# A change to a kernel

A Trainium2 kernel in Tile for eight cores. Each change is traced through the code before it is run; then its result is given, and at the end why.

## The inputs

From the reference program:

~~~python
kernel_name = 'mk_conv_seq_d2_conv_nchw256_258f44'
~~~

The reference program's inputs, by name, type and shape, before any split over the cores:

~~~text
x: bfloat16 [4, 256, 64, 64]
L0_conv_theta_w: bfloat16 [128, 256]
L0_conv_theta_b: bfloat16 [128]
L0_conv_phi_w: bfloat16 [128, 256]
L0_conv_phi_b: bfloat16 [128]
L0_conv_g_w: bfloat16 [128, 256]
L0_conv_g_b: bfloat16 [128]
L0_conv_w_w: bfloat16 [256, 128]
L0_conv_w_b: bfloat16 [256]
L0_conv_gamma: bfloat16 [256]
L0_conv_beta: bfloat16 [256]
L1_conv_theta_w: bfloat16 [32, 256]
L1_conv_theta_b: bfloat16 [32]
L1_conv_phi_w: bfloat16 [32, 256]
L1_conv_phi_b: bfloat16 [32]
L1_conv_g_w: bfloat16 [128, 256]
L1_conv_g_b: bfloat16 [128]
L1_conv_out_w: bfloat16 [256, 128]
L1_conv_out_b: bfloat16 [256]
L1_conv_gamma: bfloat16 [1]
~~~

## The kernel

This version passes the check below.

~~~python
from concourse import mybir
import concourse.bass as bass
from concourse.libnrt import logical_to_physical_core_id, PhysicalAddress, get_dma_mask_from_physical
AF = mybir.ActivationFunctionType
ALU = mybir.AluOpType
AX = mybir.AxisListType
BF = mybir.dt.bfloat16
F32 = mybir.dt.float32
NCH = 8
CW = 256
HALF = 2048.0
FULL = 4096.0
SHIFT = 45.0
def input_shard_spec():
    return {"x": (("core_a", "core_b"), None, "hbm", None)}
def _route(arm, dst_rank):
    r = arm.logical % 8
    base = arm.logical - r
    node = base + dst_rank
    dst = PhysicalAddress.from_phys(logical_to_physical_core_id(node % 128, node // 128, trn_type="TRN2"))
    mask = get_dma_mask_from_physical(arm.pa.phys, dst.phys)
    return dst, mask
def kernel(tc, ins, outs):
    nc = tc.nc
    with tc.sbuf_pool(name="sb", bufs=1) as pool, tc.psum_pool(name="ps", bufs=1) as pp:
        with tc.manual_schedule():
            _body(tc, nc, ins, outs, pool, pp)
def _body(tc, nc, ins, outs, pool, pp):
    out = outs[0]
    def T(shape, dt, name):
        return pool.tile(shape, dt, name=name)
    turn = {}
    def P(tag, shape, dt=F32):
        base, n, step = {"E": (0, 4, 1), "S": (0, 2, 2), "C": (4, 2, 1), "D": (6, 2, 1), "X": (0, 4, 1)}[tag]
        i = turn.get(tag, 0)
        turn[tag] = i + 1
        off = (base + (i % n) * step) * 2048
        return pp.tile(shape, dt, offset=off, bufs=1, name="ps_" + tag)
    def B(bank, shape, dt=F32):
        return pp.tile(shape, dt, offset=bank * 2048, bufs=1, name=f"ps_{bank}")
    V, A, G_, PE, SP = nc.vector, nc.scalar, nc.gpsimd, nc.tensor, nc.sync
    xx = T([128, 2, 2048], BF, "xx")
    xin = ins["x"][0].rearrange("(k p) a b -> p k (a b)", p=128)
    A.dma_start(out=xx[:, :, 256:512], in_=xin[:, :, 256:512])
    for lo, hi in ((0, 256), (512, 1024), (1024, 1536), (1536, 2048)):
        SP.dma_start(out=xx[:, :, lo:hi], in_=xin[:, :, lo:hi])
    wnat = T([128, 3, 256], BF, "wnat")
    for i, nm in enumerate(["phi", "g", "theta"]):
        SP.dma_start(out=wnat[:, i, :], in_=ins[f"L0_conv_{nm}_w"][:, :])
    wonat = T([128, 2, 128], BF, "wonat")
    SP.dma_start(out=wonat[:], in_=ins["L0_conv_w_w"].rearrange("(h p) i -> p h i", p=128))
    g1nat = T([128, 256], BF, "g1nat")
    SP.dma_start(out=g1nat[:], in_=ins["L1_conv_g_w"][:, :])
    ownat = T([128, 2, 128], BF, "ownat")
    SP.dma_start(out=ownat[:], in_=ins["L1_conv_out_w"].rearrange("(h p) i -> p h i", p=128))
    pid = SP.partition_id()
    A.preload_act_table_set("natural_log_exp_and_others")
    rowb = T([1, 2, 128], BF, "rowb")
    A.dma_start(out=rowb[:, 0, :], in_=ins["L0_conv_phi_b"].rearrange("(o c) -> o c", o=1))
    A.dma_start(out=rowb[:, 1, :], in_=ins["L0_conv_g_b"].rearrange("(o c) -> o c", o=1))
    ident = T([128, 128], BF, "ident")
    idf = T([128, 128], BF, "idf")
    V.memset(idf[:], 0.0)
    G_.affine_select(out=ident[:], in_=idf[:], compare_op=ALU.not_equal, fill=1.0, base=0,
                     pattern=[[-1, 128]], channel_multiplier=1)
    epsc = T([128, 1], F32, "epsc")
    V.memset(epsc[:], 1e-5)
    rowf = T([1, 2, 128], F32, "rowf")
    V.memset(rowf[:], 0.0)
    shf = T([128, 1], F32, "shf")
    V.memset(shf[:], -SHIFT)
    XT = T([128, 16, 257], BF, "XT")
    V.memset(XT[:, :, 256:257], 1.0)
    ones = T([128, 1], F32, "ones")
    V.memset(ones[:], 1.0)
    w1nat = T([96, 2, 256], BF, "w1nat")
    G_.memset(w1nat[:], 0.0)
    colb = T([128, 9], BF, "colb")
    tb1 = T([128, 1], BF, "tb1")
    G_.memset(tb1[:], 0.0)
    for i, nm in enumerate(["theta", "phi"]):
        for e in range(2):
            G_.dma_start(out=w1nat[64 * e:64 * e + 32, i, :], in_=ins[f"L1_conv_{nm}_w"][:, :])
    G_.dma_start(out=colb[:, 0:1], in_=ins["L0_conv_theta_b"].rearrange("(c o) -> c o", o=1))
    G_.dma_start(out=colb[:, 1:3], in_=ins["L0_conv_gamma"].rearrange("(h c) -> c h", h=2), allow_slow_non_contiguous=True)
    G_.dma_start(out=colb[:, 8:9], in_=ins["L1_conv_gamma"].rearrange("(o c) -> o c", o=1).broadcast_to([128, 1]))
    G_.dma_start(out=colb[:, 3:5], in_=ins["L0_conv_beta"].rearrange("(h c) -> c h", h=2), allow_slow_non_contiguous=True)
    G_.dma_start(out=colb[:, 5:6], in_=ins["L1_conv_g_b"].rearrange("(c o) -> c o", o=1))
    G_.dma_start(out=colb[:, 6:8], in_=ins["L1_conv_out_b"].rearrange("(h c) -> c h", h=2), allow_slow_non_contiguous=True)
    G_.dma_start(out=tb1[0:32, :], in_=ins["L1_conv_theta_b"].rearrange("(c o) -> c o", o=1))
    G_.dma_start(out=tb1[64:96, :], in_=ins["L1_conv_theta_b"].rearrange("(c o) -> c o", o=1))
    colf = T([128, 9], F32, "colf")
    tb1f = T([128, 1], F32, "tb1f")
    gT = T([128, 4, 132], BF, "gT")
    NM = T([128, 2, 97], BF, "NM")
    gamf = colf[:, 8:9]
    G_.tensor_scalar(rowf[:, 0, :], rowb[:, 0, :], HALF, None, ALU.mult)
    G_.memset(gT[:, :, 128:132], 1.0)
    G_.tensor_copy(colf[:], colb[:])
    G_.tensor_copy(tb1f[:], tb1[:])
    kt_rx = T([128, 128], BF, "kt_rx")
    st_rx = T([128, 8, 4], F32, "st_rx")
    phi_rx = T([96, 512], BF, "phi_rx")
    g_rx = T([128, 4, 132], BF, "g_rx")
    ok_rx = T([128, 8, 1], F32, "ok_rx")
    orx = [T([128, 8, 2, CW], BF, f"orx{k}") for k in range(NCH)]
    orx2 = [T([128, 8, 2, CW], BF, f"orx2_{k}") for k in range(NCH)]
    shared = [kt_rx, st_rx, phi_rx, g_rx, ok_rx] + orx + orx2
    with tc.collective(replica_groups=[list(range(8))], shared_outs=[s[:] for s in shared], sems=6 + 2 * NCH) as cc:
        def pair_send(dst_ap, src_ap, sem):
            for arm in tc.SwitchCoreId([mybir.EngineType.Pool], n=256):
                dst, mask = _route(arm, (arm.logical % 8) ^ 1)
                cc.remote_dma(dst_ap, src_ap, remote_sem=cc.sems[sem], pid=dst.pnc, routing_id=dst.rid,
                              dma_engine_mask=mask)
                cc.wait_inc(cc.sems[sem], bin(mask).count("1"), acquire=[dst_ap])
        def ctile(shape, dt=F32):
            return P("C", shape, dt)
        def dtile(shape, dt=F32):
            return P("D", shape, dt)
        def stile(shape, dt=F32):
            return P("S", shape, dt)
        def etile(shape, dt=F32):
            return P("E", shape, dt)
        wu = dtile([128, 128], BF)
        for _ in range(16):
            PE.transpose(wu[:], ident[:], ident[:])
        WT = T([128, 2, 384], BF, "WT")
        WoT = T([128, 256], BF, "WoT")
        outT = T([128, 256], BF, "outT")
        W1T = T([128, 2, 320], BF, "W1T")
        GG = []
        def xpose(q):
            ta = P("X", [128, 3, 256], BF)
            tb = P("X", [128, 1, 256], BF)
            for i in range(4):
                for k in range(2):
                    nt = q * 4 + i
                    dst = ta[:, i, k * 128:(k + 1) * 128] if i < 3 else tb[:, 0, k * 128:(k + 1) * 128]
                    PE.transpose(dst, xx[:, k, nt * 128:(nt + 1) * 128], ident[:])
            V.tensor_copy(XT[:, q * 4:q * 4 + 3, 0:256], ta[:])
            A.activation(out=XT[:, q * 4 + 3:q * 4 + 4, 0:256], in_=tb[:], func=AF.Copy)
        def gram(q):
            if q == 0:
                GG.append(ctile([128, 512]))
                GG.append(ctile([128, 512]))
            for i in range(4):
                nt = q * 4 + i
                PE.matmul(GG[0][:, 0:257], lhsT=XT[:, nt, 0:128], rhs=XT[:, nt, :], start=(nt == 0), stop=(nt == 15))
                PE.matmul(GG[1][:, 0:129], lhsT=XT[:, nt, 128:256], rhs=XT[:, nt, 128:257], start=(nt == 0), stop=(nt == 15))
        xpose(0)
        xpose(1)
        gram(0)
        xpose(2)
        gram(1)
        xpose(3)
        for k in range(2):
            wp = dtile([128, 3, 128], BF)
            for i in range(3):
                PE.transpose(wp[:, i, :], wnat[:, i, k * 128:(k + 1) * 128], ident[:])
            A.activation(out=WT[:, k, :], in_=wp[:].rearrange("p a b -> p (a b)"), func=AF.Copy)
        gram(2)
        wp = dtile([128, 2, 128], BF)
        for h in range(2):
            PE.transpose(wp[:, h, :], wonat[:, h, :], ident[:])
        A.activation(out=WoT[:], in_=wp[:].rearrange("p a b -> p (a b)"), func=AF.Copy)
        gram(3)
        G = T([128, 257], BF, "G")
        Gb = T([128, 257], BF, "Gb")
        G10 = T([128, 128], BF, "G10")
        A.activation(out=Gb[:, 128:257], in_=GG[1][:, 0:129], func=AF.Copy)
        V.tensor_copy(G[:], GG[0][:, 0:257])
        th0 = T([128, 2048], BF, "th0")
        thps = {}
        def theta0(q, ks=(0, 1)):
            if 0 in ks:
                thps[q] = etile([128, 512])
            tp = thps[q]
            for k in ks:
                PE.matmul(tp[:], lhsT=WT[:, k, 256:384], rhs=xx[:, k, q * 512:(q + 1) * 512], start=(k == 0), stop=(k == 1))
        def theta0_evac(q):
            A.activation(out=th0[:, q * 512:(q + 1) * 512], in_=thps[q][:], func=AF.Copy)
        scol = [G[:, 256:257], Gb[:, 256:257]]
        gblk = [[G[:, 0:128], G10[:]], [G[:, 128:256], Gb[:, 128:256]]]
        theta0(0)
        gtr = dtile([128, 128], BF)
        PE.transpose(gtr[:], G[:, 128:256], ident[:])
        A.activation(out=G10[:], in_=gtr[:], func=AF.Copy)
        theta0_evac(0)
        U = T([128, 2, 128], BF, "U")
        Uth = T([128, 2, 128], BF, "Uth")
        Up = dtile([128, 2, 128])
        def u_mm(dst, m, k, col):
            PE.matmul(dst[:, m, :], lhsT=gblk[m][k], rhs=WT[:, k, col:col + 128], start=(k == 0), stop=(k == 1))
        vps = ctile([1, 256])
        for k in range(2):
            PE.matmul(vps[:], lhsT=scol[k], rhs=WT[:, k, 0:256], start=(k == 0), stop=(k == 1))
        u_mm(Up, 1, 0, 0)
        u_mm(Up, 1, 1, 0)
        u_mm(Up, 0, 0, 0)
        u_mm(Up, 0, 1, 0)
        v2 = T([1, 256], BF, "v2")
        V.tensor_tensor(v2[:], vps[:], rowf[:].rearrange("p a b -> p (a b)"), ALU.add)
        A.activation(out=U[:], in_=Up[:], func=AF.Copy)
        theta0(1)
        theta0_evac(1)
        ktp = ctile([128, 128])
        for k in range(2):
            PE.matmul(ktp[:], lhsT=WT[:, k, 128:256], rhs=U[:, k, :], start=(k == 0), stop=False)
        PE.matmul(ktp[:], lhsT=rowb[:, 1, :], rhs=v2[:, 0:128], start=False, stop=False)
        PE.matmul(ktp[:], lhsT=v2[:, 128:256], rhs=rowb[:, 0, :], start=False, stop=True)
        KT = T([128, 128], BF, "KT")
        V.tensor_scalar(KT[:], ktp[:], 1.0 / FULL, None, ALU.mult)
        pair_send(kt_rx[:], KT[:], 0)
        vtp = ctile([1, 128])
        for k in range(2):
            PE.matmul(vtp[:], lhsT=scol[k], rhs=WT[:, k, 256:384], start=(k == 0), stop=(k == 1))
        Ut = dtile([128, 2, 128])
        for m in range(2):
            for k in range(2):
                u_mm(Ut, m, k, 256)
        A.activation(out=Uth[:], in_=Ut[:], func=AF.Copy)
        vtn = T([1, 128], BF, "vtn")
        vth = T([1, 128], BF, "vth")
        V.tensor_scalar(vtn[:], vtp[:], -1.0 / HALF, None, ALU.mult)
        V.tensor_copy(vth[:], vtp[:])
        mps = ctile([128, 1])
        for k in range(2):
            PE.matmul(mps[:], lhsT=WT[:, k, 256:384], rhs=scol[k], start=(k == 0), stop=(k == 1))
        muc = T([128, 1], BF, "muc")
        V.scalar_tensor_tensor(muc[:], mps[:], 1.0 / HALF, colf[:, 0:1], ALU.mult, ALU.add)
        Pps = dtile([128, 256])
        PE.matmul(Pps[:], lhsT=KT[:], rhs=WoT[:], start=True, stop=False)
        theta0(2)
        theta0_evac(2)
        theta0(3)
        theta0_evac(3)
        ttp = ctile([128, 128])
        for k in range(2):
            PE.matmul(ttp[:], lhsT=WT[:, k, 256:384], rhs=Uth[:, k, :], start=(k == 0), stop=False)
        PE.matmul(ttp[:], lhsT=vth[:], rhs=vtn[:], start=False, stop=True)
        Tc = T([128, 128], BF, "Tc")
        V.tensor_scalar(Tc[:], ttp[:], 1.0 / (8.0 * HALF), None, ALU.mult)
        def w1(k):
            wp = ctile([128, 320], BF)
            for i in range(2):
                PE.transpose(wp[:, i * 224:i * 224 + 96], w1nat[:, i, k * 128:(k + 1) * 128], ident[0:96, 0:96])
            PE.transpose(wp[:, 96:224], g1nat[:, k * 128:(k + 1) * 128], ident[:])
            V.tensor_copy(W1T[:, k, :], wp[:])
        w1(0)
        w1(1)
        phps = []
        gps = {}
        def phi_first(q):
            phps.append(etile([128, 512]))
            for k in range(2):
                PE.matmul(phps[q][0:96, :], lhsT=W1T[:, k, 224:320], rhs=xx[:, k, q * 512:(q + 1) * 512], start=(k == 0), stop=False)
        def g_first(q, bank):
            gps[q] = B(bank, [128, 512])
            for k in range(2):
                PE.matmul(gps[q][:], lhsT=W1T[:, k, 96:224], rhs=xx[:, k, q * 512:(q + 1) * 512], start=(k == 0), stop=False)
        phi_first(0)
        PE.matmul(Pps[:], lhsT=kt_rx[:], rhs=WoT[:], start=False, stop=True)
        Pb = T([128, 256], BF, "Pb")
        V.tensor_copy(Pb[:], Pps[:])
        PTps = dtile([128, 2, 128])
        for h in range(2):
            PE.matmul(PTps[:, h, :], lhsT=WoT[:, h * 128:(h + 1) * 128], rhs=KT[:], start=True, stop=False)
            PE.matmul(PTps[:, h, :], lhsT=WoT[:, h * 128:(h + 1) * 128], rhs=kt_rx[:], start=False, stop=True)
        PT = T([128, 2, 128], BF, "PT")
        A.activation(out=PT[:], in_=PTps[:], func=AF.Copy)
        phi_first(1)
        mub = ctile([128, 4])
        for h in range(2):
            PE.matmul(mub[:, h:h + 1], lhsT=Pb[:, h * 128:(h + 1) * 128], rhs=muc[:], start=True, stop=True)
            PE.matmul(mub[:, 2 + h:3 + h], lhsT=Pb[:, h * 128:(h + 1) * 128], rhs=colb[:, 0:1], start=True, stop=True)
        tpp = dtile([128, 2, 128])
        for h in range(2):
            PE.matmul(tpp[:, h, :], lhsT=Pb[:, h * 128:(h + 1) * 128], rhs=Tc[:], start=True, stop=True)
        phi_first(2)
        stat = T([128, 4], F32, "stat")
        mub_s = T([128, 2], F32, "mub_s")
        ptbs = T([128, 2], F32, "ptbs")
        A.activation(out=mub_s[:], in_=mub[:, 0:2], func=AF.Square, scale=0.3535533905932738)
        A.activation(out=stat[:, 2:4], in_=mub[:, 0:2], func=AF.Copy, scale=0.125)
        A.activation(out=ptbs[:], in_=mub[:, 2:4], func=AF.Copy)
        scr = T([128, 128], BF, "scr")
        qc = T([128, 2], F32, "qc")
        for h in range(2):
            V.scalar_tensor_tensor(scr[:], tpp[:, h, :], 1.0, PT[:, h, :], ALU.mult, ALU.mult, accum_out=qc[:, h:h + 1])
        V.tensor_tensor(stat[:, 0:2], qc[:], mub_s[:], ALU.add)
        inc = cc.remote_dma_broadcast_einops(st_rx[:], stat[:], remote_sem=cc.sems[1], repeat="R p f -> S p R f")
        cc.wait_inc(cc.sems[1], inc, acquire=[st_rx[:]])
        wp = B(7, [128, 2, 128], BF)
        for h in range(2):
            PE.transpose(wp[:, h, :], ownat[:, h, :], ident[:])
        phi_first(3)
        g_first(0, 4)
        g_first(1, 5)
        g_first(2, 6)
        bs = T([128, 4], F32, "bs")
        V.tensor_reduce(bs[:], st_rx[:].rearrange("p r f -> p f r"), axis=AX.X, op=ALU.add)
        nms = T([128, 2], F32, "nms")
        V.scalar_tensor_tensor(nms[:], bs[:, 2:4], -1.0, bs[:, 2:4], ALU.mult, ALU.mult)
        var = T([128, 2], F32, "var")
        for h in range(2):
            V.tensor_scalar(var[:, h:h + 1], bs[:, h:h + 1], nms[:, h:h + 1], 0.0, ALU.add, ALU.max)
        lnv = T([128, 2], F32, "lnv")
        rstd = T([128, 2], F32, "rstd")
        A.activation(out=lnv[:], in_=var[:], func=AF.Ln, bias=epsc[:])
        A.activation(out=rstd[:], in_=lnv[:], func=AF.Exp, scale=-0.5)
        A.activation(out=outT[:], in_=wp[:].rearrange("p a b -> p (a b)"), func=AF.Copy, scale=gamf)
        PTs = T([128, 2, 128], BF, "PTs")
        for h in range(2):
            V.tensor_scalar(PTs[:, h, :], PT[:, h, :], rstd[:, h:h + 1], colf[:, 1 + h:2 + h], ALU.mult, ALU.mult)
        dco = T([128, 2], F32, "dco")
        scl = T([128, 2], F32, "scl")
        dcb = T([128, 2], BF, "dcb")
        G_.tensor_tensor(scl[:], rstd[:], colf[:, 1:3], ALU.mult)
        G_.tensor_tensor(dco[:], ptbs[:], bs[:, 2:4], ALU.subtract)
        G_.tensor_tensor(dco[:], dco[:], scl[:], ALU.mult)
        G_.tensor_tensor(dco[:], dco[:], colf[:, 3:5], ALU.add)
        G_.tensor_copy(dcb[:], dco[:])
        Qp = B(7, [128, 320])
        Qa = T([128, 320], BF, "Qa")
        for h in range(2):
            PE.matmul(Qp[:, 224:320], lhsT=PTs[:, h, :], rhs=W1T[:, h, 224:320], start=(h == 0), stop=(h == 1))
        for h in range(2):
            PE.matmul(Qp[:, 0:224], lhsT=PTs[:, h, :], rhs=W1T[:, h, 0:224], start=(h == 0), stop=(h == 1))
        V.tensor_copy(Qa[:, 224:320], Qp[:, 224:320])
        V.tensor_copy(Qa[:, 0:224], Qp[:, 0:224])
        phi = T([96, 512], BF, "phi")
        pev = [T([128, 512], BF, f"pev{i}") for i in range(5)]
        pev4 = pev[4]
        pmx = [T([128, 256], BF, f"pmx{i}") for i in range(5)]
        def pool_psum(dst, src):
            V.tensor_reduce(dst.rearrange("p (y x) -> p y x", y=4),
                            src.rearrange("p (y dy x dx) -> p y x dy dx", y=4, dy=2, dx=2), axis=AX.XY, op=ALU.max)
        def phi_second(q):
            PE.matmul(phps[q][0:96, :], lhsT=Qa[:, 224:320], rhs=th0[:, q * 512:(q + 1) * 512], start=False, stop=True)
        csum = T([96, 1], F32, "csum")
        negc = T([96, 1], F32, "negc")
        pho = T([97, 512], BF, "pho")
        phr = T([97, 512], BF, "phr")
        def pool_a(i, np_):
            v = pev[i][0:np_].rearrange("p (y dy r) -> p y dy r", y=4, dy=2)
            V.tensor_tensor(pmx[i][0:np_].rearrange("p (y r) -> p y r", y=4), v[:, :, 0, :], v[:, :, 1, :], ALU.max)
        def pool_b(dst, i, np_):
            w = pmx[i][0:np_].rearrange("p (r dx) -> p r dx", dx=2)
            V.tensor_tensor(dst, w[:, :, 0], w[:, :, 1], ALU.max)
        def pool_p(i, src, np_):
            v = src.rearrange("p (y dy r) -> p y dy r", y=4, dy=2)
            G_.tensor_tensor(pmx[i][0:np_].rearrange("p (y r) -> p y r", y=4), v[:, :, 0, :], v[:, :, 1, :], ALU.max)
        def g_second(q):
            PE.matmul(gps[q][:], lhsT=Qa[:, 96:224], rhs=th0[:, q * 512:(q + 1) * 512], start=False, stop=True)
        for q in range(4):
            phi_second(q)
        A.activation(out=pev[0][0:96, :], in_=phps[1][0:96, :], func=AF.Copy)
        pool_psum(phi[:, 0:128], phps[0][0:96, :])
        A.activation(out=pev[1][0:96, :], in_=phps[2][0:96, :], func=AF.Copy)
        V.tensor_reduce(csum[:], phi[:, 0:128], axis=AX.X, op=ALU.add)
        pool_a(0, 96)
        V.tensor_scalar(negc[:], csum[:], -1.0 / 128.0, None, ALU.mult)
        pool_b(phi[:, 128:256], 0, 96)
        pool_a(1, 96)
        pool_b(phi[:, 256:384], 1, 96)
        pool_psum(phi[:, 384:512], phps[3][0:96, :])
        pair_send(phi_rx[:], phi[:], 2)
        V.tensor_scalar(pho[0:96, :], phi[:], negc[:], None, ALU.add)
        gpl = T([128, 512], BF, "gpl")
        tha = T([97, 2048], BF, "tha")
        def theta_mm(dst, lo, hi):
            for k in range(2):
                PE.matmul(dst, lhsT=W1T[:, k, 0:96], rhs=xx[:, k, lo:hi], start=(k == 0), stop=False)
            PE.matmul(dst, lhsT=Qa[:, 0:96], rhs=th0[:, lo:hi], start=False, stop=True)
        def theta(lo, hi, eng):
            tp = ctile([128, 512])
            src, dst = tp[0:96, 0:hi - lo], tha[0:96, lo:hi]
            theta_mm(src, lo, hi)
            if eng is V:
                V.tensor_scalar(dst, src, thb[:], None, ALU.add)
            else:
                A.activation(out=dst, in_=src, func=AF.Identity, bias=thb[:])
        g_second(0)
        cps = B(7, [128, 2 + CW])
        for k in range(2):
            PE.matmul(cps[0:96, 0:1], lhsT=W1T[:, k, 0:96], rhs=dcb[:, k:k + 1], start=(k == 0), stop=(k == 1))
        for k in range(2):
            PE.matmul(cps[:, 1:2], lhsT=W1T[:, k, 96:224], rhs=dcb[:, k:k + 1], start=(k == 0), stop=(k == 1))
        theta_mm(cps[0:96, 2:2 + CW], 0, CW)
        g_second(1)
        g_second(2)
        gps[3] = B(3, [128, 512])
        for k in range(2):
            PE.matmul(gps[3][:], lhsT=W1T[:, k, 96:224], rhs=xx[:, k, 1536:2048], start=(k == 0), stop=False)
        g_second(3)
        thb = T([96, 1], F32, "thb")
        gbc = T([128, 1], BF, "gbc")
        A.activation(out=pev[2][:], in_=gps[0][:], func=AF.Copy)
        A.activation(out=thb[:], in_=cps[0:96, 0:1], func=AF.Identity, bias=tb1f[0:96, :])
        A.activation(out=tha[0:96, 0:CW], in_=cps[0:96, 2:2 + CW], func=AF.Identity, bias=thb[:])
        A.activation(out=pev[3][:], in_=gps[2][:], func=AF.Copy)
        A.activation(out=pev4[:], in_=gps[3][:], func=AF.Copy)
        A.activation(out=gbc[:], in_=cps[:, 1:2], func=AF.Identity, bias=colf[:, 5:6])
        pool_a(2, 128)
        pool_b(gpl[:, 0:128], 2, 128)
        pool_psum(gpl[:, 128:256], gps[1][:])
        pool_a(3, 128)
        pool_b(gpl[:, 256:384], 3, 128)
        V.tensor_scalar(phr[0:96, :], phi_rx[:], negc[:], None, ALU.add)
        pool_a(4, 128)
        pool_b(gpl[:, 384:512], 4, 128)
        Psc = T([128, 256], BF, "Psc")
        fpss = T([128, 2], F32, "fpss")
        fin = T([128, 2], F32, "fin")
        def final_bias():
            for h in range(2):
                PE.matmul(fps[:, h:h + 1], lhsT=outT[:, h * 128:(h + 1) * 128], rhs=gbc[:], start=True, stop=True)
            V.tensor_copy(fpss[:], fps[:])
            G_.tensor_scalar(fin[:], colf[:, 6:8], gamf, None, ALU.mult)
            G_.tensor_tensor(fin[:], fin[:], fpss[:], ALU.add)
            G_.tensor_tensor(fin[:], fin[:], dco[:], ALU.add)
        mx = T([128, 4], F32, "mx")
        rl = T([128, NCH, 2], F32, "rl")
        PTl = [T([128, 2, 4, CW], BF, f"PTl{i}") for i in range(2)]
        att = [T([128, 2, 128], BF, f"att{i}") for i in range(2)]
        attT = [T([128, CW], BF, f"attT{i}") for i in range(2)]
        ot = [T([128, 2, CW], BF, f"ot{i}") for i in range(NCH)]
        keys = [pho, phr]
        vals = [gT, g_rx]
        def logits(c, hf, rows=32):
            s = stile([128, 2, 2, CW])
            for u in range(2):
                for e in range(2):
                    rg = 64 * e
                    jt = 2 * u + e
                    PE.matmul(s[:, e, u, :], lhsT=keys[hf][rg:rg + rows, jt * 128:(jt + 1) * 128],
                              rhs=tha[rg:rg + rows, c * CW:(c + 1) * CW], start=True, stop=True)
            return s
        def expo(c, hf, s, bias):
            kw = {"bias": bias} if bias is not None else {}
            A.activation(out=PTl[c % 2][:, hf], in_=s[:].rearrange("p e u i -> p (e u) i"), func=AF.Exp, **kw)
        apss = {}
        def pv(c):
            for t in range(2):
                ap_ = apss[c, t] = ctile([128, 132])
                n = 0
                for hf in range(2):
                    for sl in range(4):
                        jt = 2 * (sl % 2) + sl // 2
                        PE.matmul(ap_[:, 0:129], lhsT=PTl[c % 2][:, hf, sl, t * 128:(t + 1) * 128],
                                  rhs=vals[hf][:, jt, 0:129], start=(n == 0), stop=(n == 7))
                        n += 1
                V.reciprocal(rl[:, c, t:t + 1], ap_[:, 128:129])
                V.tensor_scalar(att[c % 2][:, t, :], ap_[:, 0:128], rl[:, c, t:t + 1], None, ALU.mult)
        ops = {}
        def out_first(c):
            ops[c] = dtile([128, 2, CW])
        def tpose(c):
            tp = dtile([128, 2, 128], BF)
            for t in range(2):
                PE.transpose(tp[:, t, :], att[c % 2][:, t, :], ident[:])
            V.tensor_copy(attT[c % 2][:], tp[:].rearrange("p t c -> p (t c)"))
        def out_mm(c, h, last):
            if not last:
                PE.matmul(ops[c][:, h, :], lhsT=Psc[:, h * 128:(h + 1) * 128], rhs=th0[:, c * CW:(c + 1) * CW], start=True, stop=False)
            else:
                PE.matmul(ops[c][:, h, :], lhsT=outT[:, h * 128:(h + 1) * 128], rhs=attT[c % 2][:], start=False, stop=True)
        def out_evac(c):
            for h in range(2):
                V.scalar_tensor_tensor(ot[c][:, h, :], ops[c][:, h, :], fin[:, h:h + 1], xx[:, h, c * CW:(c + 1) * CW], ALU.add, ALU.add)
        def send(c, slow=False):
            for arm in tc.SwitchCoreId([mybir.EngineType.Pool], n=256):
                r = arm.logical % 8
                if r == 0:
                    if not slow:
                        cc.wait_inc(cc.sems[4 + c], 3 * 16, acquire=[orx[c][:, 1:4]])
                        cc.wait_inc(cc.sems[4 + NCH + c], 4 * 8, acquire=[orx[c][:, 4:8]])
                    continue
                dst, mask = _route(arm, 0)
                sem = 5 + 2 * NCH if slow else 4 + c + (0 if r < 4 else NCH)
                cc.remote_dma((orx2 if slow else orx)[c][:, r, :, :], ot[c][:], remote_sem=cc.sems[sem], pid=dst.pnc,
                              routing_id=dst.rid, dma_engine_mask=mask)
        def stores(rx):
            ov = out.rearrange("b (h p) y x -> p b h (y x)", p=128)
            with tc.If(pid == 0):
                for c in range(NCH):
                    for r in range(8):
                        b, hf = r // 2, r % 2
                        src = ot[c][:] if r == 0 else rx[c][:, r, :, :]
                        SP.dma_start(out=ov[:, b, :, hf * 2048 + c * CW:hf * 2048 + (c + 1) * CW], in_=src)
        s0 = logits(0, 0)
        expo(0, 0, s0, shf[:])
        theta(CW, 512, V)
        gtp = dtile([128, 4, 128], BF)
        for q in range(4):
            PE.transpose(gtp[:, q, :], gpl[:, q * 128:(q + 1) * 128], ident[:])
        V.tensor_copy(gT[:, :, 0:128], gtp[:])
        pair_send(g_rx[:], gT[:], 3)
        s1 = logits(0, 1)
        expo(0, 1, s1, shf[:])
        pst = dtile([128, 256], BF)
        for h in range(2):
            PE.transpose(pst[:, h * 128:(h + 1) * 128], PTs[:, h, :], ident[:])
        V.tensor_copy(Psc[:], pst[:])
        theta(512, 1024, V)
        fps = dtile([128, 2])
        final_bias()
        theta(1024, 1536, V)
        theta(1536, 2048, V)
        s0 = logits(1, 0)
        s1 = logits(1, 1)
        for c in range(1, NCH + 1):
            pv(c - 1)
            if c < NCH:
                expo(c, 0, s0, shf[:])
            if c + 1 < NCH:
                s0 = logits(c + 1, 0)
            out_first(c - 1)
            for h in range(1):
                out_mm(c - 1, h, False)
            tpose(c - 1)
            if c < NCH:
                expo(c, 1, s1, shf[:])
            if c + 1 < NCH:
                s1 = logits(c + 1, 1)
            out_mm(c - 1, 0, True)
            out_mm(c - 1, 1, False)
            out_mm(c - 1, 1, True)
            out_evac(c - 1)
            send(c - 1)
        stores(orx)
        okt = T([128, 2 * NCH], F32, "okt")
        okc = T([128, 1], F32, "okc")
        rlv = rl[:].rearrange("p c t -> p (c t)")
        V.tensor_scalar(okt[:], rlv, 1e-30, None, ALU.is_gt)
        V.scalar_tensor_tensor(okt[:], rlv, 1e28, okt[:], ALU.is_lt, ALU.mult, accum_out=okc[:])
        inc = cc.remote_dma_broadcast_einops(ok_rx[:], okc[:], remote_sem=cc.sems[4 + 2 * NCH], repeat="R p f -> S p R f")
        cc.wait_inc(cc.sems[4 + 2 * NCH], inc, acquire=[ok_rx[:]])
        okp = ctile([1, 8])
        PE.matmul(okp[:], lhsT=ones[:], rhs=ok_rx[:].rearrange("p r f -> p (r f)"), start=True, stop=True)
        oks = T([1, 1], F32, "oks")
        V.tensor_reduce(oks[:], okp[:], axis=AX.X, op=ALU.add)
        bad = T([1, 1], mybir.dt.int32, "bad")
        V.tensor_scalar(bad[:], oks[:], 8.0 * 128 * 2 * NCH - 0.5, None, ALU.is_lt)
        redo = nc.values_load(bad[0:1, 0:1], min_val=0, max_val=1)
        with tc.If(redo):
            G_.memset(NM[:], 0.0)
            for t in (pho, phr):
                G_.memset(t[32:33, :], 1.0)
                G_.memset(t[96:97, :], 1.0)
            for c in range(NCH):
                for t in range(2):
                    s = stile([128, 2, 512])
                    for hf in range(2):
                        PE.matmul(s[:, hf, :], lhsT=tha[0:32, c * CW + t * 128:c * CW + (t + 1) * 128], rhs=keys[hf][0:32, :], start=True, stop=True)
                    V.tensor_reduce(mx[:, t:t + 1], s[:].rearrange("p f j -> p (f j)"), axis=AX.X, op=ALU.max)
                for e in range(2):
                    V.tensor_scalar(NM[:, :, 32 + 64 * e:33 + 64 * e], mx[:, 0:2].unsqueeze(2), -1.0, None, ALU.mult)
                np_ = dtile([128, 2, 128], BF)
                for t in range(2):
                    PE.transpose(np_[0:97, t, :], NM[:, t, :], ident[:])
                npv = np_[:].rearrange("p t c -> p (t c)")
                for rr in (32, 96):
                    V.tensor_copy(tha[rr:rr + 1, c * CW:(c + 1) * CW], npv[rr:rr + 1, :])
                for hf in range(2):
                    expo(c, hf, logits(c, hf, 33), None)
                pv(c)
                tpose(c)
                out_first(c)
                for h in range(2):
                    out_mm(c, h, False)
                    out_mm(c, h, True)
                out_evac(c)
                send(c, slow=True)
            for arm in tc.SwitchCoreId([mybir.EngineType.Pool], n=256):
                if arm.logical % 8 == 0:
                    cc.wait_inc(cc.sems[5 + 2 * NCH], NCH * (3 * 16 + 4 * 8), acquire=[o[:, 1:8] for o in orx2])
            stores(orx2)
~~~

## The check

Each version is built for the chip and then run in the instruction-level simulator with its race detector on. The run must end, and the outputs must be finite and agree with the reference within bounds. A version can fail by a data race, a semaphore race, a deadlock, NaN or inf, wrong values, a read of memory that it has not written, or a refusal by the build. The simulator fills memory that was never written with NaN and refuses most reads of bytes that still belong to an earlier tile. Tile gives a tile its slot at its first write; tiles of one tag take their slots in the order in which the code first writes them, while other ready work may be reordered; a deadlock over slots is found when the kernel is built.

## Change 1, to the kernel above

~~~diff
--- before.py
+++ after.py
@@ -179,13 +179,31 @@
                 PE.matmul(tp[:], lhsT=WT[:, k, 256:384], rhs=xx[:, k, q * 512:(q + 1) * 512], start=(k == 0), stop=(k == 1))
         def theta0_evac(q):
             A.activation(out=th0[:, q * 512:(q + 1) * 512], in_=thps[q][:], func=AF.Copy)
+        def w1(k):
+            wp = P("X", [128, 320], BF)
+            for i in range(2):
+                PE.transpose(wp[:, i * 224:i * 224 + 96], w1nat[:, i, k * 128:(k + 1) * 128], ident[0:96, 0:96])
+            PE.transpose(wp[:, 96:224], g1nat[:, k * 128:(k + 1) * 128], ident[:])
+            V.tensor_copy(W1T[:, k, :], wp[:])
+        phps = []
+        gps = {}
+        def phi_first(q):
+            phps.append(etile([128, 512]))
+            for k in range(2):
+                PE.matmul(phps[q][0:96, :], lhsT=W1T[:, k, 224:320], rhs=xx[:, k, q * 512:(q + 1) * 512], start=(k == 0), stop=False)
+        def g_first(q, bank):
+            gps[q] = B(bank, [128, 512])
+            for k in range(2):
+                PE.matmul(gps[q][:], lhsT=W1T[:, k, 96:224], rhs=xx[:, k, q * 512:(q + 1) * 512], start=(k == 0), stop=False)
+        def g_second(q):
+            PE.matmul(gps[q][:], lhsT=Qtg[:, 96:224], rhs=th0[:, q * 512:(q + 1) * 512], start=False, stop=True)
         scol = [G[:, 256:257], Gb[:, 256:257]]
         gblk = [[G[:, 0:128], G10[:]], [G[:, 128:256], Gb[:, 128:256]]]
-        theta0(0)
+        w1(0)
+        w1(1)
         gtr = dtile([128, 128], BF)
         PE.transpose(gtr[:], G[:, 128:256], ident[:])
         A.activation(out=G10[:], in_=gtr[:], func=AF.Copy)
-        theta0_evac(0)
         U = T([128, 2, 128], BF, "U")
         Uth = T([128, 2, 128], BF, "Uth")
         Up = dtile([128, 2, 128])
@@ -201,8 +219,8 @@
         v2 = T([1, 256], BF, "v2")
         V.tensor_tensor(v2[:], vps[:], rowf[:].rearrange("p a b -> p (a b)"), ALU.add)
         A.activation(out=U[:], in_=Up[:], func=AF.Copy)
-        theta0(1)
-        theta0_evac(1)
+        theta0(0)
+        theta0_evac(0)
         ktp = ctile([128, 128])
         for k in range(2):
             PE.matmul(ktp[:], lhsT=WT[:, k, 128:256], rhs=U[:, k, :], start=(k == 0), stop=False)
@@ -230,35 +248,15 @@
         V.scalar_tensor_tensor(muc[:], mps[:], 1.0 / HALF, colf[:, 0:1], ALU.mult, ALU.add)
         Pps = dtile([128, 256])
         PE.matmul(Pps[:], lhsT=KT[:], rhs=WoT[:], start=True, stop=False)
-        theta0(2)
-        theta0_evac(2)
-        theta0(3)
-        theta0_evac(3)
+        theta0(1)
+        theta0_evac(1)
         ttp = ctile([128, 128])
         for k in range(2):
             PE.matmul(ttp[:], lhsT=WT[:, k, 256:384], rhs=Uth[:, k, :], start=(k == 0), stop=False)
         PE.matmul(ttp[:], lhsT=vth[:], rhs=vtn[:], start=False, stop=True)
+        theta0(2, (0,))
         Tc = T([128, 128], BF, "Tc")
         V.tensor_scalar(Tc[:], ttp[:], 1.0 / (8.0 * HALF), None, ALU.mult)
-        def w1(k):
-            wp = ctile([128, 320], BF)
-            for i in range(2):
-                PE.transpose(wp[:, i * 224:i * 224 + 96], w1nat[:, i, k * 128:(k + 1) * 128], ident[0:96, 0:96])
-            PE.transpose(wp[:, 96:224], g1nat[:, k * 128:(k + 1) * 128], ident[:])
-            V.tensor_copy(W1T[:, k, :], wp[:])
-        w1(0)
-        w1(1)
-        phps = []
-        gps = {}
-        def phi_first(q):
-            phps.append(etile([128, 512]))
-            for k in range(2):
-                PE.matmul(phps[q][0:96, :], lhsT=W1T[:, k, 224:320], rhs=xx[:, k, q * 512:(q + 1) * 512], start=(k == 0), stop=False)
-        def g_first(q, bank):
-            gps[q] = B(bank, [128, 512])
-            for k in range(2):
-                PE.matmul(gps[q][:], lhsT=W1T[:, k, 96:224], rhs=xx[:, k, q * 512:(q + 1) * 512], start=(k == 0), stop=False)
-        phi_first(0)
         PE.matmul(Pps[:], lhsT=kt_rx[:], rhs=WoT[:], start=False, stop=True)
         Pb = T([128, 256], BF, "Pb")
         V.tensor_copy(Pb[:], Pps[:])
@@ -268,7 +266,7 @@
             PE.matmul(PTps[:, h, :], lhsT=WoT[:, h * 128:(h + 1) * 128], rhs=kt_rx[:], start=False, stop=True)
         PT = T([128, 2, 128], BF, "PT")
         A.activation(out=PT[:], in_=PTps[:], func=AF.Copy)
-        phi_first(1)
+        theta0(2, (1,))
         mub = ctile([128, 4])
         for h in range(2):
             PE.matmul(mub[:, h:h + 1], lhsT=Pb[:, h * 128:(h + 1) * 128], rhs=muc[:], start=True, stop=True)
@@ -276,7 +274,7 @@
         tpp = dtile([128, 2, 128])
         for h in range(2):
             PE.matmul(tpp[:, h, :], lhsT=Pb[:, h * 128:(h + 1) * 128], rhs=Tc[:], start=True, stop=True)
-        phi_first(2)
+        theta0(3)
         stat = T([128, 4], F32, "stat")
         mub_s = T([128, 2], F32, "mub_s")
         ptbs = T([128, 2], F32, "ptbs")
@@ -290,13 +288,16 @@
         V.tensor_tensor(stat[:, 0:2], qc[:], mub_s[:], ALU.add)
         inc = cc.remote_dma_broadcast_einops(st_rx[:], stat[:], remote_sem=cc.sems[1], repeat="R p f -> S p R f")
         cc.wait_inc(cc.sems[1], inc, acquire=[st_rx[:]])
-        wp = B(7, [128, 2, 128], BF)
+        theta0_evac(2)
+        theta0_evac(3)
+        wp = dtile([128, 2, 128], BF)
         for h in range(2):
             PE.transpose(wp[:, h, :], ownat[:, h, :], ident[:])
-        phi_first(3)
+        A.activation(out=outT[:], in_=wp[:].rearrange("p a b -> p (a b)"), func=AF.Copy, scale=gamf)
+        for q in range(4):
+            phi_first(q)
         g_first(0, 4)
         g_first(1, 5)
-        g_first(2, 6)
         bs = T([128, 4], F32, "bs")
         V.tensor_reduce(bs[:], st_rx[:].rearrange("p r f -> p f r"), axis=AX.X, op=ALU.add)
         nms = T([128, 2], F32, "nms")
@@ -308,7 +309,6 @@
         rstd = T([128, 2], F32, "rstd")
         A.activation(out=lnv[:], in_=var[:], func=AF.Ln, bias=epsc[:])
         A.activation(out=rstd[:], in_=lnv[:], func=AF.Exp, scale=-0.5)
-        A.activation(out=outT[:], in_=wp[:].rearrange("p a b -> p (a b)"), func=AF.Copy, scale=gamf)
         PTs = T([128, 2, 128], BF, "PTs")
         for h in range(2):
             V.tensor_scalar(PTs[:, h, :], PT[:, h, :], rstd[:, h:h + 1], colf[:, 1 + h:2 + h], ALU.mult, ALU.mult)
@@ -320,58 +320,42 @@
         G_.tensor_tensor(dco[:], dco[:], scl[:], ALU.mult)
         G_.tensor_tensor(dco[:], dco[:], colf[:, 3:5], ALU.add)
         G_.tensor_copy(dcb[:], dco[:])
-        Qp = B(7, [128, 320])
-        Qa = T([128, 320], BF, "Qa")
-        for h in range(2):
-            PE.matmul(Qp[:, 224:320], lhsT=PTs[:, h, :], rhs=W1T[:, h, 224:320], start=(h == 0), stop=(h == 1))
-        for h in range(2):
-            PE.matmul(Qp[:, 0:224], lhsT=PTs[:, h, :], rhs=W1T[:, h, 0:224], start=(h == 0), stop=(h == 1))
-        V.tensor_copy(Qa[:, 224:320], Qp[:, 224:320])
-        V.tensor_copy(Qa[:, 0:224], Qp[:, 0:224])
+        Qp1 = B(7, [128, 96])
+        Qp2 = B(6, [128, 224])
+        Qphi = T([128, 96], BF, "Qphi")
+        Qtg = T([128, 224], BF, "Qtg")
+        for h in range(2):
+            PE.matmul(Qp1[:], lhsT=PTs[:, h, :], rhs=W1T[:, h, 224:320], start=(h == 0), stop=(h == 1))
+        for h in range(2):
+            PE.matmul(Qp2[:], lhsT=PTs[:, h, :], rhs=W1T[:, h, 0:224], start=(h == 0), stop=(h == 1))
+        V.tensor_copy(Qphi[:], Qp1[:])
+        A.activation(out=Qtg[:], in_=Qp2[:], func=AF.Copy)
         phi = T([96, 512], BF, "phi")
-        pev = [T([128, 512], BF, f"pev{i}") for i in range(5)]
-        pev4 = pev[4]
-        pmx = [T([128, 256], BF, f"pmx{i}") for i in range(5)]
+        pev = [T([128, 512], BF, f"pev{i}") for i in range(6)]
+        pmx = [T([128, 256], BF, f"pmx{i}") for i in range(6)]
         def pool_psum(dst, src):
             V.tensor_reduce(dst.rearrange("p (y x) -> p y x", y=4),
                             src.rearrange("p (y dy x dx) -> p y x dy dx", y=4, dy=2, dx=2), axis=AX.XY, op=ALU.max)
         def phi_second(q):
-            PE.matmul(phps[q][0:96, :], lhsT=Qa[:, 224:320], rhs=th0[:, q * 512:(q + 1) * 512], start=False, stop=True)
+            PE.matmul(phps[q][0:96, :], lhsT=Qphi[:], rhs=th0[:, q * 512:(q + 1) * 512], start=False, stop=True)
         csum = T([96, 1], F32, "csum")
         negc = T([96, 1], F32, "negc")
         pho = T([97, 512], BF, "pho")
         phr = T([97, 512], BF, "phr")
         def pool_a(i, np_):
-            v = pev[i][0:np_].rearrange("p (y dy r) -> p y dy r", y=4, dy=2)
-            V.tensor_tensor(pmx[i][0:np_].rearrange("p (y r) -> p y r", y=4), v[:, :, 0, :], v[:, :, 1, :], ALU.max)
+            V.tensor_tensor(pmx[i][0:np_], pev[i][0:np_, 0:256], pev[i][0:np_, 256:512], ALU.max)
         def pool_b(dst, i, np_):
-            w = pmx[i][0:np_].rearrange("p (r dx) -> p r dx", dx=2)
-            V.tensor_tensor(dst, w[:, :, 0], w[:, :, 1], ALU.max)
-        def pool_p(i, src, np_):
-            v = src.rearrange("p (y dy r) -> p y dy r", y=4, dy=2)
-            G_.tensor_tensor(pmx[i][0:np_].rearrange("p (y r) -> p y r", y=4), v[:, :, 0, :], v[:, :, 1, :], ALU.max)
-        def g_second(q):
-            PE.matmul(gps[q][:], lhsT=Qa[:, 96:224], rhs=th0[:, q * 512:(q + 1) * 512], start=False, stop=True)
-        for q in range(4):
-            phi_second(q)
-        A.activation(out=pev[0][0:96, :], in_=phps[1][0:96, :], func=AF.Copy)
-        pool_psum(phi[:, 0:128], phps[0][0:96, :])
-        A.activation(out=pev[1][0:96, :], in_=phps[2][0:96, :], func=AF.Copy)
-        V.tensor_reduce(csum[:], phi[:, 0:128], axis=AX.X, op=ALU.add)
-        pool_a(0, 96)
-        V.tensor_scalar(negc[:], csum[:], -1.0 / 128.0, None, ALU.mult)
-        pool_b(phi[:, 128:256], 0, 96)
-        pool_a(1, 96)
-        pool_b(phi[:, 256:384], 1, 96)
-        pool_psum(phi[:, 384:512], phps[3][0:96, :])
-        pair_send(phi_rx[:], phi[:], 2)
-        V.tensor_scalar(pho[0:96, :], phi[:], negc[:], None, ALU.add)
+            w = pmx[i][0:np_].rearrange("p (y dy r) -> p y dy r", y=4, dy=2)
+            V.tensor_tensor(dst.rearrange("p (y r) -> p y r", y=4), w[:, :, 0, :], w[:, :, 1, :], ALU.max)
+        def evac_dx(i, src, np_):
+            A.activation(out=pev[i][0:np_].rearrange("p (dx r) -> p dx r", dx=2),
+                         in_=src.rearrange("p (r dx) -> p dx r", dx=2), func=AF.Copy)
         gpl = T([128, 512], BF, "gpl")
         tha = T([97, 2048], BF, "tha")
         def theta_mm(dst, lo, hi):
             for k in range(2):
                 PE.matmul(dst, lhsT=W1T[:, k, 0:96], rhs=xx[:, k, lo:hi], start=(k == 0), stop=False)
-            PE.matmul(dst, lhsT=Qa[:, 0:96], rhs=th0[:, lo:hi], start=False, stop=True)
+            PE.matmul(dst, lhsT=Qtg[:, 0:96], rhs=th0[:, lo:hi], start=False, stop=True)
         def theta(lo, hi, eng):
             tp = ctile([128, 512])
             src, dst = tp[0:96, 0:hi - lo], tha[0:96, lo:hi]
@@ -380,35 +364,48 @@
                 V.tensor_scalar(dst, src, thb[:], None, ALU.add)
             else:
                 A.activation(out=dst, in_=src, func=AF.Identity, bias=thb[:])
-        g_second(0)
+        thb = T([96, 1], F32, "thb")
+        gbc = T([128, 1], BF, "gbc")
+        for q in range(4):
+            phi_second(q)
         cps = B(7, [128, 2 + CW])
         for k in range(2):
             PE.matmul(cps[0:96, 0:1], lhsT=W1T[:, k, 0:96], rhs=dcb[:, k:k + 1], start=(k == 0), stop=(k == 1))
         for k in range(2):
             PE.matmul(cps[:, 1:2], lhsT=W1T[:, k, 96:224], rhs=dcb[:, k:k + 1], start=(k == 0), stop=(k == 1))
         theta_mm(cps[0:96, 2:2 + CW], 0, CW)
+        g_second(0)
         g_second(1)
-        g_second(2)
-        gps[3] = B(3, [128, 512])
-        for k in range(2):
-            PE.matmul(gps[3][:], lhsT=W1T[:, k, 96:224], rhs=xx[:, k, 1536:2048], start=(k == 0), stop=False)
-        g_second(3)
-        thb = T([96, 1], F32, "thb")
-        gbc = T([128, 1], BF, "gbc")
-        A.activation(out=pev[2][:], in_=gps[0][:], func=AF.Copy)
+        for q, bank in ((2, 6), (3, 3)):
+            g_first(q, bank)
+            g_second(q)
+        for q in (1, 2, 3):
+            evac_dx(q - 1, phps[q][0:96, :], 96)
         A.activation(out=thb[:], in_=cps[0:96, 0:1], func=AF.Identity, bias=tb1f[0:96, :])
         A.activation(out=tha[0:96, 0:CW], in_=cps[0:96, 2:2 + CW], func=AF.Identity, bias=thb[:])
-        A.activation(out=pev[3][:], in_=gps[2][:], func=AF.Copy)
-        A.activation(out=pev4[:], in_=gps[3][:], func=AF.Copy)
-        A.activation(out=gbc[:], in_=cps[:, 1:2], func=AF.Identity, bias=colf[:, 5:6])
-        pool_a(2, 128)
-        pool_b(gpl[:, 0:128], 2, 128)
-        pool_psum(gpl[:, 128:256], gps[1][:])
+        evac_dx(3, gps[0][:], 128)
+        evac_dx(4, gps[1][:], 128)
+        evac_dx(5, gps[2][:], 128)
+        pool_psum(phi[:, 0:128], phps[0][0:96, :])
+        pool_a(0, 96)
+        V.tensor_reduce(csum[:], phi[:, 0:32], axis=AX.X, op=ALU.add)
+        pool_b(phi[:, 128:256], 0, 96)
+        V.tensor_scalar(negc[:], csum[:], -1.0 / 32.0, None, ALU.mult)
+        pool_a(1, 96)
+        pool_b(phi[:, 256:384], 1, 96)
+        pool_a(2, 96)
+        pool_b(phi[:, 384:512], 2, 96)
+        G_.tensor_tensor(gbc[:], cps[:, 1:2], colf[:, 5:6], ALU.add)
+        pair_send(phi_rx[:], phi[:], 2)
+        V.tensor_scalar(pho[0:96, :], phi[:], negc[:], None, ALU.add)
         pool_a(3, 128)
-        pool_b(gpl[:, 256:384], 3, 128)
+        pool_a(4, 128)
+        pool_b(gpl[:, 0:128], 3, 128)
+        pool_b(gpl[:, 128:256], 4, 128)
+        pool_a(5, 128)
+        pool_psum(gpl[:, 384:512], gps[3][:])
+        pool_b(gpl[:, 256:384], 5, 128)
         V.tensor_scalar(phr[0:96, :], phi_rx[:], negc[:], None, ALU.add)
-        pool_a(4, 128)
-        pool_b(gpl[:, 384:512], 4, 128)
         Psc = T([128, 256], BF, "Psc")
         fpss = T([128, 2], F32, "fpss")
         fin = T([128, 2], F32, "fin")
@@ -492,7 +489,7 @@
         expo(0, 0, s0, shf[:])
         theta(CW, 512, V)
         gtp = dtile([128, 4, 128], BF)
-        for q in range(4):
+        for q in (0, 1, 2, 3):
             PE.transpose(gtp[:, q, :], gpl[:, q * 128:(q + 1) * 128], ident[:])
         V.tensor_copy(gT[:, :, 0:128], gtp[:])
         pair_send(g_rx[:], gT[:], 3)
@@ -501,16 +498,16 @@
         pst = dtile([128, 256], BF)
         for h in range(2):
             PE.transpose(pst[:, h * 128:(h + 1) * 128], PTs[:, h, :], ident[:])
-        V.tensor_copy(Psc[:], pst[:])
+        A.activation(out=Psc[:], in_=pst[:], func=AF.Copy)
         theta(512, 1024, V)
         fps = dtile([128, 2])
         final_bias()
-        theta(1024, 1536, V)
-        theta(1536, 2048, V)
         s0 = logits(1, 0)
         s1 = logits(1, 1)
         for c in range(1, NCH + 1):
             pv(c - 1)
+            if c in (1, 2):
+                theta(512 + 512 * c, 1024 + 512 * c, V)
             if c < NCH:
                 expo(c, 0, s0, shf[:])
             if c + 1 < NCH:
~~~

### Trace

1. The diff, hunk by hunk.
   - `w1`, `phi_first`, `g_first` and `g_second` move up. `w1` takes tag "X" instead of "C", and `w1(0)`, `w1(1)` run before `gtr`.
   - `theta0(0..3)` and their evacuations shift later. `theta0(2)` is split by `ks`.
   - `wp` for `outT` takes tag "D" instead of bank 7, and `outT` is evacuated earlier. All four `phi_first` run after the stat broadcast. `g_first(2, 6)` leaves this place.
   - `Qp`/`Qa` become `Qp1` (bank 7), `Qp2` (bank 6), `Qphi` and `Qtg`.
   - Pooling takes the dx maximum first, through `evac_dx`. `pev` and `pmx` grow to six.
   - `csum` covers 32 columns, scaled by -1/32.
   - `gps[2]` and `gps[3]` are opened before the `phps` evacuations.
   - `gbc` moves from ScalarE to `G_.tensor_tensor`.
   - `Psc` is evacuated on ScalarE. The last two `theta` calls go into the loop at c = 1, 2.

2. Tag "X" for `w1`. `xpose` takes two X tiles for each of four q, so `turn["X"]` is 8. The two new tiles get 8 % 4 = 0 and 9 % 4 = 1, banks 0 and 1. Bank 0 last held `ta` of q = 2, bank 1 its `tb`, both already evacuated in code. `theta0(0)` takes E index 0, bank 0, after `V.tensor_copy(W1T[:, k, :], wp[:])`. The tile is 320 bf16 = 640 bytes, inside one bank. Columns 0:96, 96:224 and 224:320 are all written. Closed.

3. The split `theta0(2)`. Does `ks=(1,)` find its tile? `if 0 in ks: thps[q] = etile(...)` made it, with start=True at k = 0. The second call adds with start=False, stop=True. E index 2 is bank 2. The matmuls between go to D (6, 7), so no start clears bank 2's bits. `theta0(3)` uses bank 3. `theta0_evac(2)` and `(3)` precede `phi_first`, whose E indices 4..7 return to banks 0..3. The order holds.

4. `outT`. `wp = dtile(...)` follows `tpp`, whose readers are the `qc` operations above it. `gamf` is `colf[:, 8:9]`, written by `G_.tensor_copy(colf[:], colb[:])` long before. Nothing stale is read.

5. `Qp1` and `Qp2`. Bank 6 or 7 may hold the D tile `wp`; its reader, the `outT` activation, stands earlier. `gps[0]` and `gps[1]` sit in 4 and 5. Shapes are [128, 96] into `Qphi` and [128, 224] into `Qtg`. `theta_mm` reads `Qtg[:, 0:96]` and `g_second` reads `Qtg[:, 96:224]`, matching W1T columns 0:96 and 96:224. `g_second` is defined before `Qtg` is assigned, but it is first called afterwards. No printed use of `Qa` or `pev4` survives.

6. Bank 3. `gps[3]` opens in bank 3 by `for q, bank in ((2, 6), (3, 3))`, while `phps[3]`, E index 7, also bank 3, is read only later in code, by `evac_dx(2, phps[3][0:96, :], 96)`. Does that make a cycle? PE's `g_first(3, 3)` must wait for the evacuation on ScalarE. ScalarE's queue ahead of it holds `Qtg` and `evac_dx(0..1)`, which need `phi_second(0..3)` and `Qp2`, all earlier on PE. The dependency graph has no cycle by itself. However, the tile is first written before the earlier tile's last read in code order, under `manual_schedule`; whether the builder's slot pass tolerates that is not shown. It stays an open possibility of D.

7. Pooling arithmetic. 512 columns are 8 rows of 64. `evac_dx` writes `p (dx r)` from `p (r dx)`, r = 256, so `pool_a` takes the maximum of columns 0:256 and 256:512 over dx. The result is 8 rows of 32; `pool_b` views it as y = 4, dy = 2, r = 32 and writes 4 × 32 = 128. This is the same 2×2 maximum. Trips: i = 0..2 cover phi q = 1..3, with q = 0 by `pool_psum`; i = 3..5 cover g q = 0..2, with q = 3 by `pool_psum`. Every 128-column slice of `phi` and `gpl` is written.

8. `csum`. Does the 32-column mean alter the result? `negc` is subtracted equally from `pho` and `phr`, so each query's logits over all keys shift by one constant. Softmax cancels it; only the margin about `SHIFT` changes, and the redo branch takes a maximum. The slice `phi[:, 0:32]` is written by the `pool_psum` before it.

9. `gbc`. The new line is `G_.tensor_tensor(gbc[:], cps[:, 1:2], colf[:, 5:6], ALU.add)`. `cps` is `B(7, [128, 2 + CW])`, and `B` calls `pp.tile`, with `pp` opened by `tc.psum_pool`. So the first input is in PSUM bank 7 and the issuing engine is `nc.gpsimd`. Is there a copy to SBUF first? No line copies `cps[:, 1:2]` out. The other consumers, `thb` and `tha`, are ScalarE reads. Compare `final_bias`: `V.tensor_copy(fpss[:], fps[:])` stands before `G_.tensor_tensor(fin[:], fin[:], fpss[:], ALU.add)`, because the operand starts in PSUM. The Trainium skill's PSUM page states that GpSimd can neither read nor write PSUM and that an operation of that engine with a PSUM operand fails the back end's verifier. The engine is named explicitly, so no automatic choice of engine can route it elsewhere. The operand is illegal on every schedule.

10. The loop's `theta`. At c = 1 it writes `tha` 1024:1536, at c = 2 1536:2048. `logits(c + 1, 0)` first needs column 1024 for chunk 4, at c = 3; chunk 6 needs 1536, at c = 5. Both writes precede these reads. The C tile is taken between `pv` calls, whose `ap_` tiles are read at once. `Psc` on ScalarE reads PSUM and writes SBUF, which is legal.

11. Weighing. Steps 2 to 5, 7, 8 and 10 close. Step 6 leaves a possible slot trouble that depends on the builder. Step 9 is certain and independent of schedule: a GpSimd instruction with a PSUM source. The forecast is a refusal at build on the `gbc` line.

Verdict before the run: the build refuses it (chance of passing: 4 in 100).

### Result

The version was refused by the build.

~~~text
ValueError: I-1045 (InstTensorTensor): ins[0], tensor 'ps_7_1010', is in PSUM, which the Pool engine (nc.gpsimd) cannot read or write, and the compiler refuses it. Issue this instruction on nc.vector or nc.scalar, or give it a tensor in SBUF
~~~

## Trying a fix

Step 9 found this fault. `ps_7_1010` is `cps`, placed by `B(7, ...)`, and `ins[0]` is its column `cps[:, 1:2]` in the `gbc` addition on `nc.gpsimd`. A PSUM-capable engine must add; VectorE keeps this work off ScalarE. No other printed `G_` line reads PSUM.

~~~diff
--- before.py
+++ after.py
@@ -396,5 +396,5 @@
         pool_a(2, 96)
         pool_b(phi[:, 384:512], 2, 96)
-        G_.tensor_tensor(gbc[:], cps[:, 1:2], colf[:, 5:6], ALU.add)
+        V.tensor_tensor(gbc[:], cps[:, 1:2], colf[:, 5:6], ALU.add)
         pair_send(phi_rx[:], phi[:], 2)
         V.tensor_scalar(pho[0:96, :], phi[:], negc[:], None, ALU.add)
~~~

VectorE may take one PSUM input, and `colf` is in SBUF, so the operands become legal. The addition waits only on `cps` matmuls that stand earlier on the tensor queue. The refusal may have hidden trouble in bank 3, where `gps[3]` is first written before `phps[3]` is read in code. That write should wait for `evac_dx(2, ...)`, whose inputs come earlier, so no cycle appears. SBUF space for the sixth `pev` and `pmx` is a smaller risk. Chance of passing: 82 in 100.

The patched version passed the check.

The run confirms that the addition is legal on VectorE, and the bank 3 and SBUF risks did not come true; the patched version was not run on a chip. The patch cures the fault and gives up Pool for this sum, which ScalarE could also take. "waits only on `cps` matmuls" is false: on VectorE's queue the line also follows `pool_b(phi[:, 384:512], 2, 96)`, whose data comes from `evac_dx(2, ...)`. "A PSUM-capable engine must add" is too strict: VectorE or ScalarE could instead copy the column to SBUF for Pool to add, as `final_bias` does with `fps`.

## Why change 1 failed

The rule that decides is that GpSimd cannot touch PSUM. It comes from the message and from the Trainium skill's PSUM page, and timing plays no part. Before the change, a ScalarE activation with `colf[:, 5:6]` as bias computed `gbc`, on an engine that reads PSUM, and `final_bias` still copies `fps` to `fpss` on VectorE before Pool adds it.

On a chip. The build refuses this version, so no program exists and nothing reaches a chip.

The trace in hindsight. The forecast was right, and step 9 decided it.

One loose step: step 6 asks about bank 3 and leaves "an open possibility of D". The patched version keeps `for q, bank in ((2, 6), (3, 3))` and `evac_dx(2, phps[3][0:96, :], 96)` as they were and passed, so the doubt is settled. Tiles placed by offset that overlap keep their first writes in program order, each waiting for the last use of the earlier tile on its bytes. The first write of `gps[3]` therefore waits for `evac_dx(2, ...)`, whose matmuls stand earlier on PE. The step also overstates a dependency: `evac_dx(0..1)` read only what `phi_second(1)` and `phi_second(2)` finish, and `phi_second(3)` feeds `evac_dx(2, ...)`; its finding of no cycle stands.

Step 8 has a slip of wording: it says that `negc` is subtracted, but both lines add it with `ALU.add`, since it already holds the negated mean; the step's conclusion stands.

Recounted and holding: X indices 8 and 9 give banks 0 and 1; E indices 4 to 7 give banks 0 to 3; the `w1` tile is 640 bytes; each pooled slice is 128 columns; chunk 4 starts at column 1024.

To carry over. When an instruction is issued on `nc.gpsimd`, trace every operand, inputs and output, back to its pool: a tile from the PSUM pool, or a slice of one, is refused at build. Give the instruction operands in SBUF, with a copy by VectorE or ScalarE where the data is in PSUM, or issue it on one of those two engines.
